# A change to a kernel

A Trainium2 kernel in Tile for eight cores. Each change is traced through the code before it is run; then its result is given, and at the end why.

## The inputs

From the reference program:

~~~python
kernel_name = 'mk_adaln_ffn_d1_seqx_r4_78fc6b'
~~~

The reference program's inputs, by name, type and shape, before any split over the cores:

~~~text
x: bfloat16 [32, 256, 256]
cond_512: bfloat16 [32, 128]
L0_cond_k_aff_w: bfloat16 [256, 128]
L0_cond_k_aff_b: bfloat16 [256]
L0_cond_k_w: bfloat16 [256, 256]
L0_cond_k_b: bfloat16 [256]
L0_cond_o_aff_w: bfloat16 [256, 128]
L0_cond_o_aff_b: bfloat16 [256]
L0_cond_o_w: bfloat16 [256, 256]
L0_cond_o_b: bfloat16 [256]
L0_ffn_router_w: bfloat16 [16, 256]
L0_ffn_gate_up_proj: bfloat16 [16, 256, 512]
L0_ffn_down_proj: bfloat16 [16, 256, 256]
L0_ffn_shared_gate_w: bfloat16 [1024, 256]
L0_ffn_shared_up_w: bfloat16 [1024, 256]
L0_ffn_shared_down_w: bfloat16 [256, 1024]
~~~

## The kernel

This version passes the check below.

~~~python
import concourse.bass as bass
from concourse import mybir
BF = mybir.dt.bfloat16
F32 = mybir.dt.float32
I32 = mybir.dt.int32
U32 = mybir.dt.uint32
ACT = mybir.ActivationFunctionType
OP = mybir.AluOpType
AX = mybir.AxisListType
PE = mybir.EngineType.PE
NB = 23
NPAIR = 12
SLOTS = NPAIR * 128
def input_shard_spec():
    cores = ("core_a", "core_b", "hbm")
    return {"x": (cores, None, None), "cond_512": (cores, None)}
def kernel(tc, ins, outs):
    nc = tc.nc
    with (
        tc.sbuf_pool(name="const", bufs=1) as cp,
        tc.sbuf_pool(name="work", bufs=1) as wp,
        tc.tile_pool(name="dram", bufs=1, space=bass.MemoryType.DRAM) as dp,
        tc.tile_pool(name="ps", bufs=8, space=bass.MemoryType.PSUM) as pp,
    ):
        _body(tc, nc, ins, outs, cp, wp, dp, pp)
def _body(tc, nc, ins, outs, cp, wp, dp, pp):
        x = ins["x"]
        out = outs[0]
        def bank(shape=(128, 512), dt=F32):
            return pp.tile(list(shape), dt, name="bank", tag="bank")
        def after(inst, prev, sync=True):
            tc.add_manual_dep(
                inst.ins,
                prev.ins.name,
                mybir.DependencyInfo(
                    mybir.DependencyClass.Sync if sync else mybir.DependencyClass.NoSync,
                    mybir.DependencyReason.DATA,
                ),
            )
        setup_pool = tc.sbuf_pool(name="setup", bufs=1)
        sp_ = setup_pool.__enter__()
        ip = sp_.tile([128, 1], I32, name="ip")
        nc.gpsimd.iota(ip[:], pattern=[[0, 1]], base=0, channel_multiplier=1)
        iff = cp.tile([128, 128], I32, name="iff")
        nc.gpsimd.iota(iff[:], pattern=[[1, 128]], base=0, channel_multiplier=0)
        pq = sp_.tile([128, 2], I32, name="pq")
        nc.vector.tensor_scalar(pq[:, 0:1], ip[:], 4, None, op0=OP.arith_shift_right)
        nc.vector.tensor_scalar(pq[:, 1:2], ip[:], 15, None, op0=OP.bitwise_and)
        fq = sp_.tile([128, 128], I32, name="fq")
        nc.vector.tensor_scalar(fq[:], iff[:], 4, None, op0=OP.arith_shift_right)
        pf = sp_.tile([128, 3], F32, name="pf")
        nc.vector.tensor_copy(pf[:, 0:1], ip[:])
        nc.vector.tensor_copy(pf[:, 1:3], pq[:])
        ff = cp.tile([128, 128], F32, name="ff")
        nc.vector.tensor_copy(ff[:], iff[:])
        fqf = sp_.tile([128, 128], F32, name="fqf")
        nc.vector.tensor_copy(fqf[:], fq[:])
        ident = cp.tile([128, 128], BF, name="ident")
        nc.vector.tensor_scalar(ident[:], ff[:], pf[:, 0:1], None, op0=OP.is_equal)
        ut = cp.tile([128, 128], BF, name="ut")
        nc.vector.tensor_scalar(ut[:], ff[:], pf[:, 0:1], None, op0=OP.is_gt)
        bdneg = cp.tile([128, 128], BF, name="bdneg")
        nc.vector.tensor_scalar(bdneg[:], fqf[:], pf[:, 1:2], -1.0, op0=OP.is_equal, op1=OP.mult)
        cmask = cp.tile([128, 8], F32, name="cmask")
        nc.vector.tensor_scalar(cmask[:], ff[:, 0:8], pf[:, 1:2], None, op0=OP.is_equal)
        cbias = cp.tile([128, 8], F32, name="cbias")
        nc.vector.tensor_scalar(cbias[:], cmask[:], 30000.0, -30000.0, op0=OP.mult, op1=OP.add)
        hmask = cp.tile([128, 16], BF, name="hmask")
        last_mask = nc.vector.tensor_scalar(hmask[:], ff[:, 0:16], pf[:, 2:3], None, op0=OP.is_equal)
        ones = cp.tile([128, 128], BF, name="ones")
        nc.vector.memset(ones[:], 1.0)
        Kb = wp.tile([128, 8, 16, 64], BF, name="Kb", tag="Kb")
        warm = sp_.tile([128, 1], F32, name="warm")
        eps = cp.tile([128, 1], F32, name="eps")
        nc.vector.memset(eps[:], 1e-8)
        nc.scalar.activation(warm[:], eps[:], ACT.Sqrt)
        cond = sp_.tile([4, 128], BF, name="cond")
        aff = sp_.tile([128, 2, 2, 128], BF, name="aff")
        w_k = sp_.tile([128, 2, 256], BF, name="w_k")
        w_kp = sp_.tile([128, 2, 256], BF, name="w_kp")
        w_o = sp_.tile([128, 2, 256], BF, name="w_o")
        rt = sp_.tile([16, 256], BF, name="rt")
        x_sb = cp.tile([128, 8, 256], BF, name="x_sb")
        affb = sp_.tile([128, 2, 2], BF, name="affb")
        bias = cp.tile([128, 2, 2], BF, name="bias")
        bkp = sp_.tile([128, 2], BF, name="bkp")
        nc.sync.dma_start(out=aff[:, 0], in_=ins["L0_cond_k_aff_w"][:, :].rearrange("(h p) s -> p h s", p=128))
        nc.scalar.dma_start(out=cond[:], in_=ins["cond_512"][:, :])
        nc.scalar.dma_start(out=aff[:, 1], in_=ins["L0_cond_o_aff_w"][:, :].rearrange("(h p) s -> p h s", p=128))
        nc.sync.dma_start(out=x_sb[:, 0:4], in_=x[0:2, :, :].rearrange("b (h p) i -> p (b h) i", p=128))
        nc.scalar.dma_start(out=affb[:, 0, :], in_=ins["L0_cond_k_aff_b"][:].rearrange("(h p) -> p h", p=128))
        for oh in range(2):
            nc.sync.dma_start(
                out=w_kp[:, oh, :],
                in_=ins["L0_cond_k_w"][oh * 128 : (oh + 1) * 128, :].rearrange("(h d) s -> d h s", d=16),
            )
        nc.scalar.dma_start(out=affb[:, 1, :], in_=ins["L0_cond_o_aff_b"][:].rearrange("(h p) -> p h", p=128))
        nc.scalar.dma_start(out=w_k[:], in_=ins["L0_cond_k_w"][:, :].rearrange("(h p) s -> p h s", p=128))
        nc.sync.dma_start(out=w_o[:], in_=ins["L0_cond_o_w"][:, :].rearrange("(h p) s -> p h s", p=128))
        nc.sync.dma_start(out=x_sb[:, 4:8], in_=x[2:4, :, :].rearrange("b (h p) i -> p (b h) i", p=128))
        nc.sync.dma_start(out=rt[:], in_=ins["L0_ffn_router_w"][:, :])
        sg = sp_.tile([128, 8, 256], BF, name="sg")
        su = sp_.tile([128, 8, 256], BF, name="su")
        sd = sp_.tile([128, 2, 1024], BF, name="sd")
        nc.sync.dma_start(out=sg[:], in_=ins["L0_ffn_shared_gate_w"][:, :].rearrange("(c p) h -> p c h", p=128))
        nc.sync.dma_start(out=su[:], in_=ins["L0_ffn_shared_up_w"][:, :].rearrange("(c p) h -> p c h", p=128))
        for n, nm in enumerate(("L0_cond_k_b", "L0_cond_o_b")):
            nc.gpsimd.dma_start(out=bias[:, n, :], in_=ins[nm][:].rearrange("(h p) -> p h", p=128))
        for oh in range(2):
            nc.gpsimd.dma_start(
                out=bkp[:, oh : oh + 1],
                in_=ins["L0_cond_k_b"][oh * 128 : (oh + 1) * 128].rearrange("(h d one) -> d h one", d=16, one=1),
            )
        nc.gpsimd.memset(Kb[:], 0.0)
        wgu = cp.tile([128, 16, 2, 512], BF, name="wgu")
        wdn = cp.tile([128, 16, 2, 256], BF, name="wdn")
        xd = dp.tile([SLOTS, 256], BF, name="xd")
        yds = [dp.tile([SLOTS, 256], BF, name=f"yd{c}") for c in range(2)]
        zero = cp.tile([128, 256], BF, name="zero")
        nc.vector.memset(zero[:], 0.0)
        def transpose_to(dst, srcs):
            b = bank((128, 1024), BF)
            n = 0
            for s in srcs:
                k = s.shape[0]
                nc.tensor.transpose(b[: s.shape[1], n : n + k], s, ident[:k, :k])
                n += k
            return b, n
        def evac(i, o, s):
            if i % 2:
                nc.scalar.copy(o, s)
            else:
                nc.vector.tensor_copy(o, s)
        affT = sp_.tile([128, 512], BF, name="affT")
        condT = sp_.tile([128, 4], BF, name="condT")
        affbf = sp_.tile([128, 2, 2], F32, name="affbf")
        b, n = transpose_to(None, [cond[:], aff[:, 0, 0], aff[:, 0, 1], aff[:, 1, 0], aff[:, 1, 1]])
        nc.vector.tensor_copy(condT[:], b[:, 0:4])
        nc.vector.tensor_copy(affT[:], b[:, 4:516])
        after(nc.vector.tensor_copy(affbf[:], affb[:]), last_mask, False)
        sty_ps = bank()
        for m in range(2):
            for ih in range(2):
                c = (m * 2 + ih) * 4
                nc.tensor.matmul(
                    sty_ps[:, c : c + 4],
                    lhsT=affT[:, (m * 2 + ih) * 128 : (m * 2 + ih + 1) * 128],
                    rhs=condT[:],
                    start=(c == 0),
                    stop=(c == 12),
                    skip_group_check=True,
                )
        sty = cp.tile([128, 2, 2, 4], F32, name="sty")
        nc.vector.tensor_tensor(
            sty[:].rearrange("p a b c -> p (a b) c"),
            sty_ps[:, 0:16].rearrange("p (a c) -> p a c", c=4),
            affbf[:].rearrange("p a b -> p (a b)").unsqueeze(2).to_broadcast([128, 4, 4]),
            op=OP.add,
        )
        sty2 = sp_.tile([128, 2, 2, 4], F32, name="sty2")
        s2 = sp_.tile([128, 2, 2, 2, 4], BF, name="s2")
        nc.vector.tensor_tensor(sty2[:], sty[:], sty[:], op=OP.mult)
        nc.vector.tensor_copy(s2[:, :, :, 0], sty2[:])
        nc.vector.tensor_tensor(s2[:, :, :, 1], sty2[:], s2[:, :, :, 0], op=OP.subtract)
        rT = sp_.tile([128, 2, 16], BF, name="rT")
        dem = cp.tile([128, 3, 2, 4], F32, name="dem")
        def setup_k(prev):
            b, n = transpose_to(None, [w_k[:, oh, ih * 128 : (ih + 1) * 128] for ih in range(2) for oh in range(2)])
            t_ = cp.tile([128, 2, 256], BF, name="wkT")
            after(nc.vector.tensor_copy(t_[:].rearrange("p a b -> p (a b)"), b[:, 0:512]), prev, False)
            pi = fq
            pp2 = sp_.tile([128, 512], F32, name="pp2", tag="wf2")
            pif, pm = pp2[:, 0:128], pp2[:, 128:256]
            nc.vector.tensor_scalar(pi[:], iff[:], 15, 3, op0=OP.bitwise_and, op1=OP.arith_shift_left)
            nc.vector.tensor_copy(pif, pi[:])
            nc.vector.tensor_tensor(pif, pif, fqf[:], op=OP.add)
            nc.vector.tensor_scalar(pm, pif, pf[:, 0:1], None, op0=OP.is_equal)
            d_ps = bank()
            nc.tensor.matmul(
                d_ps[:, 0:8], lhsT=pm, rhs=dem[:, 1].rearrange("p a b -> p (a b)"), start=True, stop=True
            )
            nc.vector.tensor_copy(dem[:, 0].rearrange("p a b -> p (a b)"), d_ps[:, 0:8])
            return t_
        def setup_weight(nm, m, wsrc, pool, fast):
            srcs = [wsrc[:, oh, ih * 128 : (ih + 1) * 128] for ih in range(2) for oh in range(2)]
            if nm == "o":
                srcs += [rt[:, 0:128], rt[:, 128:256]]
            b, n = transpose_to(None, srcs)
            t_ = pool.tile([128, 2, 256], BF, name=f"w{nm}T")
            h2 = sp_.tile([128, 2, 2, 256], BF, name=f"w{nm}2", tag="w2", bufs=2)
            f2 = sp_.tile([128, 512], F32, name=f"w{nm}f", tag="wf2")
            flat = t_[:].rearrange("p a b -> p (a b)")
            nc.vector.tensor_copy(flat, b[:, 0:512])
            if nm == "o":
                nc.vector.tensor_copy(rT[:].rearrange("p a b -> p (a b)"), b[:, 512:544])
            hi = h2[:, 0].rearrange("p a b -> p (a b)")
            lo = h2[:, 1].rearrange("p a b -> p (a b)")
            if fast:
                nc.scalar.activation(hi, flat, ACT.Square)
                nc.vector.tensor_tensor(f2[:], flat, flat, op=OP.mult)
                nc.vector.tensor_tensor(lo, f2[:], hi, op=OP.subtract)
            else:
                nc.scalar.activation(hi, flat, ACT.Square)
                nc.gpsimd.tensor_tensor(f2[:], flat, flat, op=OP.mult)
                nc.gpsimd.tensor_tensor(lo, f2[:], hi, op=OP.subtract)
            var_ps = bank()
            n = 0
            for oh in range(2):
                for ih in range(2):
                    for wl, sl in ((0, 0), (0, 1), (1, 0)):
                        nc.tensor.matmul(
                            var_ps[:, oh * 4 : oh * 4 + 4],
                            lhsT=h2[:, wl, ih, oh * 128 : (oh + 1) * 128],
                            rhs=s2[:, 0 if m < 2 else 1, ih, sl],
                            start=(n == 0),
                            stop=(n == 11),
                            skip_group_check=True,
                        )
                        n += 1
            sq = sp_.tile([128, 8], F32, name="sq", bufs=3)
            nc.scalar.activation(sq[:], var_ps[:, 0:8], ACT.Sqrt, bias=eps[:, 0:1])
            nc.vector.reciprocal(dem[:, m].rearrange("p a b -> p (a b)"), sq[:])
            if nm == "o":
                nc.scalar.activation(warm[:], sq[:, 0:1], ACT.Exp, scale=0.0)
            return t_
        vf = cp.tile([128, 2, 2], F32, name="vf")
        bkpf = cp.tile([128, 2], F32, name="bkpf")
        after(nc.vector.tensor_copy(bkpf[:], bkp[:]), last_mask, False)
        after(nc.vector.tensor_copy(vf[:], bias[:]), last_mask, False)
        sgT = cp.tile([128, 2, 8, 128], BF, name="sgT")
        suT = cp.tile([128, 2, 8, 128], BF, name="suT")
        sdT = cp.tile([128, 8, 256], BF, name="sdT")
        def shared_weights():
            i = 0
            for src, dst in ((sg, sgT), (su, suT)):
                for ih in range(2):
                    b, n = transpose_to(None, [src[:, c, ih * 128 : (ih + 1) * 128] for c in range(8)])
                    evac(i, dst[:, ih].rearrange("p a b -> p (a b)"), b[:])
                    i += 1
            for half in range(2):
                b, n = transpose_to(
                    None, [sd[:, hc, c * 128 : (c + 1) * 128] for c in range(half * 4, half * 4 + 4) for hc in range(2)]
                )
                evac(i, sdT[:, half * 4 : half * 4 + 4].rearrange("p a b -> p (a b)"), b[:])
                i += 1
        Kd = [dp.tile([2, 8, 16, 8, 64], BF, name=f"Kd{c}") for c in range(2)]
        Vd = [dp.tile([8, 2, 128, 128], BF, name=f"Vd{c}") for c in range(2)]
        Ad = [dp.tile([8, 256, 128], BF, name=f"Ad{c}") for c in range(2)]
        hT = cp.tile([128, 2, 1024], BF, name="hT")
        rev = cp.tile([128, 16], F32, name="rev")
        nc.vector.tensor_scalar(rev[:], ff[:, 0:16], -1.0, 16.0, op0=OP.mult, op1=OP.add)
        thr = cp.tile([128, 7], F32, name="thr")
        nc.vector.tensor_scalar(thr[:], ff[:, 0:7], 64.0, 64.0, op0=OP.mult, op1=OP.add)
        e64 = cp.tile([128, 16], F32, name="e64")
        nc.vector.tensor_scalar(e64[:], ff[:, 0:16], 64.0, None, op0=OP.mult)
        c960 = cp.tile([128, 16], F32, name="c960")
        nc.vector.tensor_scalar(c960[:], ff[:, 0:16], -64.0, 960.0, op0=OP.mult, op1=OP.add)
        def project_x(c):
            xh = wp.tile([128, 2, 512], BF, name="xh")
            xl = wp.tile([128, 2, 512], BF, name="xl")
            tbs = []
            for ih in range(2):
                tb = bank((128, 1024), BF)
                for t in range(4):
                    nc.tensor.transpose(
                        tb[:, t * 128 : (t + 1) * 128], x_sb[:, c * 4 + t, ih * 128 : (ih + 1) * 128], ident[:]
                    )
                tbs.append(tb)
            for ih in range(2):
                for b2 in range(2):
                    sl = slice(b2 * 256, (b2 + 1) * 256)
                    s = sty[:, 0, ih, c * 2 + b2 : c * 2 + b2 + 1]
                    nc.scalar.activation(xh[:, ih, sl], tbs[ih][:, sl], ACT.Copy, scale=s)
            return xh, xl, tbs
        def project_k(c, xh):
            Ks = wp.tile([128, 2, 8, 64], BF, name="Ks")
            for oh in range(2):
                kp = bank()
                for ih in range(2):
                    nc.tensor.matmul(kp[:], lhsT=wkTp[:, ih, oh * 128 : (oh + 1) * 128], rhs=xh[:, ih], start=(ih == 0), stop=(ih == 1))
                for b2 in range(2):
                    bb = c * 2 + b2
                    src = kp[:, b2 * 256 : (b2 + 1) * 256].rearrange("p (t g) -> p t g", t=4)
                    dst = Ks[:, oh, b2 * 4 : b2 * 4 + 4]
                    sc, bi = dem[:, 1, oh, bb : bb + 1], bkpf[:, oh : oh + 1]
                    if b2:
                        last = nc.vector.tensor_scalar(dst, src, sc, bi, op0=OP.mult, op1=OP.add)
                    else:
                        nc.scalar.activation(dst, src, ACT.Identity, scale=sc, bias=bi)
                nc.sync.dma_start(
                    out=Kd[c][oh].rearrange("t d h g -> (d h) t g"), in_=Ks[:, oh]
                )
            return last
        def load_kp(c):
            Kp = wp.tile([128, 2, 8, 64], BF, name="Kp", bufs=2)
            nc.sync.dma_start(
                out=Kp[:].rearrange("p o h g -> p o (h g)"), in_=Kd[c][:].rearrange("o t d h g -> (t d) o (h g)")
            )
            return Kp
        def project_v(c, xh, xl, tbs):
            for ih in range(2):
                for b2 in range(2):
                    sl = slice(b2 * 256, (b2 + 1) * 256)
                    s = sty[:, 0, ih, c * 2 + b2 : c * 2 + b2 + 1]
                    nc.vector.scalar_tensor_tensor(
                        xl[:, ih, sl], tbs[ih][:, sl], s, xh[:, ih, sl], op0=OP.mult, op1=OP.subtract
                    )
            Vs = wp.tile([128, 2, 8, 2, 64], BF, name="Vs", bufs=2)
            for oh in range(2):
                vp = bank()
                k = 0
                for ih in range(2):
                    for xx in (xh, xl):
                        vm = nc.tensor.matmul(
                            vp[:], lhsT=wkT[:, ih, oh * 128 : (oh + 1) * 128], rhs=xx[:, ih], start=(k == 0), stop=(k == 3)
                        )
                        if c:
                            after(vm, chain["mm"], False)
                        k += 1
                src = [vp[:, b2 * 256 : (b2 + 1) * 256].rearrange("p (t g) -> p t g", t=4) for b2 in range(2)]
                hi = [Vs[:, oh, b2 * 4 : b2 * 4 + 4, 0] for b2 in range(2)]
                vfl = wp.tile([128, 2, 4, 64], F32, name="vfl")
                for b2 in range(2):
                    bb = c * 2 + b2
                    d = nc.vector.tensor_scalar(
                        vfl[:, b2], src[b2], dem[:, 0, oh, bb : bb + 1], vf[:, 0, oh : oh + 1], op0=OP.mult, op1=OP.add
                    )
                    if c:
                        after(d, chain["qb"], False)
                for b2 in range(2):
                    bb = c * 2 + b2
                    nc.scalar.activation(
                        hi[b2], src[b2], ACT.Identity, scale=dem[:, 0, oh, bb : bb + 1], bias=vf[:, 0, oh : oh + 1]
                    )
                    nc.gpsimd.tensor_tensor(Vs[:, oh, b2 * 4 : b2 * 4 + 4, 1], vfl[:, b2], hi[b2], op=OP.subtract)
                nc.gpsimd.dma_start(
                    out=Vd[c][:, oh].rearrange("t p g -> p t g"), in_=Vs[:, oh].rearrange("p t l g -> p t (l g)")
                )
        def load_vt(c):
            Vt = wp.tile([128, 17, 2, 64], BF, name="Vt", tag="Vt", bufs=2)
            nc.vector.memset(Vt[:, 16], 1.0)
            nc.gpsimd.dma_start(
                out=Vt[:, 0:16].rearrange("p d l g -> p (d l g)"),
                in_=Vd[c][:].rearrange("t o (h d) g -> (t o h) (d g)", h=8),
            )
            return Vt
        def load_kb(c):
            for t in range(8):
                (nc.sync if t < 5 or c else nc.gpsimd).dma_start(
                    out=Kb[t * 16 : (t + 1) * 16, t].rearrange("p (o h) g -> p o (h g)", o=2),
                    in_=Kd[c][:, t].rearrange("o d h g -> d o (h g)"),
                )
        chain = {}
        def attend_s(c, Kp):
            Qb = wp.tile([128, 64, 8, 16], BF, name="Qb", tag="big", bufs=2)
            Kr = Kp[:].rearrange("p o h g -> p (o h) g")
            Kbv = Kb[:].rearrange("p t j g -> p (t j) g")
            m = wp.tile([128, 64], BF, name="m")
            me = wp.tile([128, 64, 16], BF, name="me")
            Q = wp.tile([128, 64, 16], BF, name="Q")
            sps = []
            for h in range(2):
                sp = bank()
                for g in range(32):
                    nc.tensor.matmul(
                        sp[:, g * 16 : (g + 1) * 16],
                        lhsT=Kbv[:, :, h * 32 + g],
                        rhs=Kr[:, :, h * 32 + g],
                        start=(g == 0),
                        stop=(g == 31),
                        skip_group_check=True,
                    )
                sps.append(sp)
            prev = None
            for h in range(2):
                sp = sps[h]
                gs = slice(h * 32, (h + 1) * 32)
                red = nc.vector.tensor_reduce(
                    m[:, gs], sp[:].rearrange("p (g i) -> p g i", i=16), axis=AX.X, op=OP.max
                )
                if prev is not None:
                    after(red, prev, False)
                prev = nc.vector.tensor_tensor(
                    me[:, gs],
                    m[:, gs].unsqueeze(2).to_broadcast([128, 32, 16]),
                    hmask[:].unsqueeze(1).to_broadcast([128, 32, 16]),
                    op=OP.mult,
                )
                mm = nc.tensor.matmul(
                    sp[:],
                    lhsT=bdneg[:],
                    rhs=me[:, gs].rearrange("p g i -> p (g i)"),
                    start=False,
                    stop=True,
                    skip_group_check=True,
                )
                nc.scalar.activation(
                    Q[:, gs].rearrange("p g i -> p (g i)"), sp[:], ACT.Exp, scale=0.25
                )
                for t in (7, 6):
                    nc.scalar.activation(
                        Qb[:, gs, t], sp[:].rearrange("p (g i) -> p g i", i=16), ACT.Exp, scale=0.25, bias=cbias[:, t : t + 1]
                    )
            for h in range(2):
                gs = slice(h * 32, (h + 1) * 32)
                nc.gpsimd.tensor_scalar(Qb[:, gs, 5], Q[:, gs], cmask[:, 5:6], None, op0=OP.mult)
                for t in range(5):
                    d = nc.vector.tensor_scalar(Qb[:, gs, t], Q[:, gs], cmask[:, t : t + 1], None, op0=OP.mult)
                    if t == 0:
                        after(d, prev, False)
            chain["mm"], chain["qb"] = mm, d
            return Qb
        def attend_av(c, Qb, Vt):
            At = wp.tile([128, 16, 2, 64], BF, name="At", bufs=2)
            for g0, gn in ((0, 22), (22, 21), (43, 21)):
                ap_ = bank()
                for g in range(gn):
                    o = g * 17
                    q = Qb[:, g0 + g].rearrange("p t i -> p (t i)")
                    nc.tensor.matmul(
                        ap_[:, o : o + 17], lhsT=q, rhs=Vt[:, :, 0, g0 + g],
                        start=(g == 0), stop=False, skip_group_check=True,
                    )
                    nc.tensor.matmul(
                        ap_[:, o : o + 16], lhsT=q, rhs=Vt[:, 0:16, 1, g0 + g],
                        start=False, stop=(g == gn - 1), skip_group_check=True,
                    )
                av = ap_[:, 0 : gn * 17].rearrange("p (g d) -> p g d", d=17)
                rz = wp.tile([128, 22], F32, name="rz", bufs=2)
                nc.vector.reciprocal(rz[:, 0:gn], av[:, :, 16])
                Af = wp.tile([128, 16, 22], F32, name="Af", bufs=2)
                nc.vector.tensor_tensor(
                    Af[:, :, 0:gn],
                    av[:, :, 0:16].rearrange("p g d -> p d g"),
                    rz[:, 0:gn].unsqueeze(1).to_broadcast([128, 16, gn]),
                    op=OP.mult,
                )
                nc.scalar.copy(At[:, :, 0, g0 : g0 + gn], Af[:, :, 0:gn])
                nc.vector.tensor_tensor(
                    At[:, :, 1, g0 : g0 + gn], Af[:, :, 0:gn], At[:, :, 0, g0 : g0 + gn], op=OP.subtract
                )
            nc.sync.dma_start(
                out=Ad[c][:].rearrange("t (i d) g -> (t i) (d g)", i=16), in_=At[:].rearrange("p d l g -> p (d l g)")
            )
            piece()
            AT = [wp.tile([128, 2, 8, 64], BF, name=f"AT{hh}", bufs=2) for hh in range(2)]
            for hl in range(2):
                for hh in range(2):
                    nc.sync.dma_start(
                        out=AT[hh][:, hl],
                        in_=Ad[c][:, hh * 128 : (hh + 1) * 128, hl * 64 : (hl + 1) * 64].rearrange("t p g -> p t g"),
                    )
            return AT
        def hidden_h(c, AT):
            for oh in range(2):
                hp = bank()
                for b2 in range(2):
                    bb = c * 2 + b2
                    for hh in range(2):
                        nc.tensor.matmul(
                            hp[:, b2 * 256 : (b2 + 1) * 256],
                            lhsT=woS[:, bb, hh, oh * 128 : (oh + 1) * 128],
                            rhs=AT[hh][:, 0, b2 * 4 : b2 * 4 + 4, :],
                            start=(b2 == 0 and hh == 0),
                            stop=(b2 == 1 and hh == 1),
                            skip_group_check=True,
                        )
                for b2 in range(2):
                    bb = c * 2 + b2
                    dst = hT[:, oh, c * 512 + b2 * 256 : c * 512 + (b2 + 1) * 256]
                    src = hp[:, b2 * 256 : (b2 + 1) * 256]
                    sc, bi = dem[:, 2, oh, bb : bb + 1], vf[:, 1, oh : oh + 1]
                    if b2:
                        nc.vector.tensor_scalar(dst, src, sc, bi, op0=OP.mult, op1=OP.add)
                    else:
                        nc.scalar.activation(dst, src, ACT.Identity, scale=sc, bias=bi)
        def hidden_r(c, AT):
            lp = bank()
            for t in range(4):
                bb = c * 2 + t // 2
                n = 0
                for hh in range(2):
                    for al, rl in ((0, 0), (0, 1), (1, 0)):
                        nc.tensor.matmul(
                            lp[:, t * 16 : (t + 1) * 16],
                            lhsT=AT[hh][:, al, 2 * t : 2 * t + 2, :].rearrange("p t g -> p (t g)"),
                            rhs=RW[:, hh, bb, rl],
                            start=(t == 0 and n == 0),
                            stop=False,
                            skip_group_check=True,
                        )
                        n += 1
                for hl in range(2):
                    nc.tensor.matmul(
                        lp[:, t * 16 : (t + 1) * 16],
                        lhsT=ones[0:1, :],
                        rhs=lbr[:, hl],
                        start=False,
                        stop=(t == 3 and hl == 1),
                        skip_group_check=True,
                    )
            L = lp[:, 0:64].rearrange("p (t e) -> p t e", e=16)
            mx = wp.tile([128, 4], F32, name="mx")
            nc.vector.tensor_reduce(mx[:], L, axis=AX.X, op=OP.max)
            eq = wp.tile([128, 4, 16], F32, name="eq")
            for t in range(4):
                nc.vector.scalar_tensor_tensor(
                    eq[:, t], L[:, t], mx[:, t : t + 1], rev[:], op0=OP.is_equal, op1=OP.mult
                )
            idr = wp.tile([128, 4], F32, name="idr")
            nc.vector.tensor_reduce(idr[:], eq[:], axis=AX.X, op=OP.max)
            th = wp.tile([128, 4], F32, name="th")
            nc.scalar.activation(th[:], mx[:], ACT.Tanh, scale=0.5)
            oneh = wp.tile([128, 4, 16], BF, name="oneh")
            nc.vector.tensor_tensor(
                oneh[:],
                rev[:].unsqueeze(1).to_broadcast([128, 4, 16]),
                idr[:].unsqueeze(2).to_broadcast([128, 4, 16]),
                op=OP.is_equal,
            )
            yield
            rp = bank()
            nc.tensor.matmul(
                rp[:, 0:64], lhsT=ut[:], rhs=oneh[:].rearrange("p t e -> p (t e)"), start=True, stop=False, skip_group_check=True
            )
            for t in range(3):
                nc.tensor.matmul(
                    rp[:, (t + 1) * 16 : 64],
                    lhsT=ones[:],
                    rhs=oneh[:, t : t + 1].to_broadcast([128, 3 - t, 16]),
                    start=False,
                    stop=False,
                    skip_group_check=True,
                )
            for t in range(4):
                nc.tensor.matmul(
                    rp[:, 64:80], lhsT=ones[:], rhs=oneh[:, t], start=False, stop=(t == 3), skip_group_check=True
                )
            sc = wp.tile([128, 4], F32, name="sc")
            nc.vector.tensor_scalar(sc[:], th[:], 0.5, 0.5, op0=OP.mult, op1=OP.add)
            xsS = wp.tile([128, 4, 256], BF, name="xsS", tag="me")
            tb = bank((128, 1024), BF)
            for t in range(4):
                for oh in range(2):
                    nc.tensor.transpose(
                        tb[:, t * 256 + oh * 128 : t * 256 + (oh + 1) * 128],
                        hT[:, oh, c * 512 + t * 128 : c * 512 + (t + 1) * 128],
                        ident[:],
                    )
            for t in range(4):
                if t % 2:
                    nc.vector.tensor_scalar(xsS[:, t], tb[:, t * 256 : (t + 1) * 256], sc[:, t : t + 1], None, op0=OP.mult)
                else:
                    nc.scalar.activation(xsS[:, t], tb[:, t * 256 : (t + 1) * 256], ACT.Copy, scale=sc[:, t : t + 1])
            novx = wp.tile([128, 16, 7], F32, name="novx")
            nc.vector.tensor_tensor(
                novx[:],
                rp[:, 64:80].unsqueeze(2).to_broadcast([128, 16, 7]),
                thr[:].unsqueeze(1).to_broadcast([128, 16, 7]),
                op=OP.is_gt,
            )
            nov = wp.tile([128, 16], F32, name="nov")
            nc.vector.tensor_reduce(nov[:], novx[:], axis=AX.X, op=OP.add)
            rpe = wp.tile([128, 4, 16], F32, name="rpe")
            rpv = rp[:, 0:64].rearrange("p (t e) -> p t e", e=16)
            nc.vector.tensor_tensor(rpe[:], rpv, e64[:].unsqueeze(1).to_broadcast([128, 4, 16]), op=OP.add)
            inc = wp.tile([128, 16], F32, name="inc")
            nc.vector.tensor_tensor_scan(inc[:], nov[:], nov[:], 0.0, op0=OP.add, op1=OP.bypass)
            ovd = wp.tile([128, 16], F32, name="ovd")
            nc.vector.tensor_tensor(ovd[:], inc[:], nov[:], op=OP.subtract)
            nc.vector.scalar_tensor_tensor(ovd[:], ovd[:], 64.0, c960[:], op0=OP.mult, op1=OP.add)
            osel = wp.tile([128, 4, 16], F32, name="osel")
            nc.vector.scalar_tensor_tensor(
                osel[:], rpv, 64.0, ovd[:].unsqueeze(1).to_broadcast([128, 4, 16]), op0=OP.is_ge, op1=OP.mult
            )
            nc.vector.tensor_tensor(osel[:], osel[:], rpe[:], op=OP.add)
            nc.vector.tensor_tensor(osel[:], osel[:], oneh[:], op=OP.mult)
            slot = wp.tile([128, 4], U32, name="slot", bufs=2)
            with nc.allow_low_precision(reason="one nonzero small integer per row"):
                chain["slot"] = nc.vector.tensor_reduce(slot[:], osel[:], axis=AX.X, op=OP.add)
            scat = []
            for t in range(4):
                d = nc.gpsimd.indirect_dma_start(
                    out=xd[:, :],
                    out_offset=bass.IndirectOffsetOnAxis(ap=slot[:, t : t + 1], axis=0),
                    in_=xsS[:, t],
                    in_offset=None,
                )
                for p in scat:
                    tc.declare_no_dep(d.ins, p.ins, reason="distinct slots")
                scat.append(d)
            ovx = wp.tile([1, 7, 16], F32, name="ovx")
            nc.vector.tensor_tensor(
                ovx[:],
                inc[0:1].unsqueeze(1).to_broadcast([1, 7, 16]),
                ff[0:1, 0:7].unsqueeze(2).to_broadcast([1, 7, 16]),
                op=OP.is_le,
            )
            ove = wp.tile([1, 7], F32, name="ove")
            nc.vector.tensor_reduce(ove[:], ovx[:], axis=AX.X, op=OP.add)
            ovi = wp.tile([1, 7], I32, name="ovi", bufs=2)
            nc.vector.tensor_scalar(ovi[:], ove[:], 15.0, None, op0=OP.min)
            xb = qp.tile([128, NPAIR, 256], BF, name="xb")
            for q in range(3):
                d = nc.gpsimd.dma_start(
                    out=xb[:, q * 4 : q * 4 + 4],
                    in_=xd[q * 512 : (q + 1) * 512, :].rearrange("(n p) h -> p n h", p=128),
                )
                for s in scat:
                    after(d, s)
            yield xb, slot, ovi
        def shared(c):
            a = qp.tile([128, 8, 512], BF, name="a", tag="a")
            for f in range(8):
                gp = bank()
                up = bank()
                for src, ps in ((sgT, gp), (suT, up)):
                    for ih in range(2):
                        nc.tensor.matmul(
                            ps[:], lhsT=src[:, ih, f], rhs=hT[:, ih, c * 512 : (c + 1) * 512], start=(ih == 0), stop=(ih == 1)
                        )
                s = qp.tile([128, 512], BF, name="sil", bufs=2)
                nc.scalar.activation(s[:], gp[:], ACT.Silu)
                mu = nc.vector.tensor_tensor(a[:, f], up[:], s[:], op=OP.mult)
                if f == 3:
                    sl = yield
                if f == 4:
                    after(mu, sl, False)
            shr = wp.tile([128, 4, 256], F32, name="shr", tag="At", bufs=2)
            for t in range(0, 4, 2):
                dp_ = bank()
                for t2 in range(2):
                    for f in range(8):
                        nc.tensor.matmul(
                            dp_[:, t2 * 256 : (t2 + 1) * 256],
                            lhsT=a[:, f, (t + t2) * 128 : (t + t2 + 1) * 128],
                            rhs=sdT[:, f],
                            start=(t2 == 0 and f == 0),
                            stop=(t2 == 1 and f == 7),
                            skip_group_check=True,
                        )
                nc.vector.tensor_tensor(
                    shr[:, t : t + 2],
                    dp_[:].rearrange("p (a b) -> p a b", a=2),
                    x_sb[:, c * 4 + t : c * 4 + t + 2],
                    op=OP.add,
                )
            yield shr
        def shared_tail(c, pre, mine, h, aa, ygs):
            a = aa[:, h]
            o = c * 512 + h * 256
            for f in range(8):
                gp = bank()
                for k, src in enumerate((sgT, suT)):
                    for ih in range(2):
                        nc.tensor.matmul(
                            gp[:, k * 256 : (k + 1) * 256],
                            lhsT=src[:, ih, f],
                            rhs=hT[:, ih, o : o + 256],
                            start=(k == 0 and ih == 0),
                            stop=(k == 1 and ih == 1),
                            skip_group_check=True,
                        )
                s = qp.tile([128, 512], BF, name="sil", bufs=2)
                nc.scalar.activation(s[:, 0:256], gp[:, 0:256], ACT.Silu)
                nc.vector.tensor_tensor(a[:, f], gp[:, 256:512], s[:, 0:256], op=OP.mult)
            for t in range(h * 2, h * 2 + 2):
                nc.vector.tensor_tensor(pre[:, t], x_sb[:, c * 4 + t], ygs[t], op=OP.add)
            dp_ = bank()
            for t2 in range(2):
                for f in range(8):
                    nc.tensor.matmul(
                        dp_[:, t2 * 256 : (t2 + 1) * 256],
                        lhsT=a[:, f, t2 * 128 : (t2 + 1) * 128],
                        rhs=sdT[:, f],
                        start=(t2 == 0 and f == 0),
                        stop=(t2 == 1 and f == 7),
                        skip_group_check=True,
                    )
            nc.vector.tensor_tensor(
                mine[:, h * 2 : h * 2 + 2],
                dp_[:].rearrange("p (a b) -> p a b", a=2),
                pre[:, h * 2 : h * 2 + 2],
                op=OP.add,
            )
        def stage(c, ovi):
            a = wp.tile([128, 8, 16, 64], BF, name=f"wst{c}", tag="Kb")
            flat = a[:].rearrange("p a b c -> p (a b c)")
            views = [flat[:, k * 1536 : (k + 1) * 1536] for k in range(5)]
            for k in range(2):
                b = wp.tile([128, 17, 2, 64], BF, name=f"wsu{c}{k}", tag="Vt", bufs=2)
                views.append(b[:].rearrange("p a b c -> p (a b c)")[:, 0:1536])
            res = []
            for k in range(NB - 16):
                eng, et = (nc.gpsimd, mybir.EngineType.Pool) if k % 2 else (nc.vector, mybir.EngineType.DVE)
                e = nc.values_load(ovi[0:1, k : k + 1], engines=[et], min_val=0, max_val=15)
                gu = views[k][:, 0:1024].rearrange("p (k f) -> p k f", k=2)
                dn = views[k][:, 1024:1536].rearrange("p (k f) -> p k f", k=2)
                eng.tensor_copy(views[k][:, 0:1024].unsqueeze(1), wgu[:, bass.ds(e, 1)].rearrange("p e k f -> p e (k f)"))
                eng.tensor_copy(views[k][:, 1024:1536].unsqueeze(1), wdn[:, bass.ds(e, 1)].rearrange("p e k f -> p e (k f)"))
                res.append((gu, dn))
            return res
        def experts(c, xb, slot, ovi):
            st = stage(c, ovi)
            yd = yds[c]
            xTs = {}
            acts = {}
            ybs = {}
            def wg(k, kh, f0):
                return wgu[:, k, kh, f0 : f0 + 128] if k < 16 else st[k - 16][0][:, kh, f0 : f0 + 128]
            def wd(k, fh):
                return wdn[:, k, fh] if k < 16 else st[k - 16][1][:, fh]
            def flip(h):
                tb = bank((128, 1024), BF)
                for kh in range(2):
                    for j in range(4):
                        o = kh * 512 + j * 128
                        nc.tensor.transpose(tb[:, o : o + 128], xb[:, h * 4 + j, kh * 128 : (kh + 1) * 128], ident[:])
                xT = wp.tile([128, 2, 512], BF, name="xT", tag="xh" if h % 2 == 0 else "xl")
                flat = xT[:].rearrange("p a b -> p (a b)")
                if h % 2 == 0:
                    nc.scalar.copy(flat, tb[:])
                else:
                    nc.vector.tensor_copy(flat, tb[:])
                xTs[h] = xT
            def gate_up(q):
                xT = xTs[q // 2]
                n = min(4, NB - q * 4)
                gb = bank()
                ub = bank()
                for ps, half in ((gb, 0), (ub, 1)):
                    for j in range(n):
                        for fh in range(2):
                            for kh in range(2):
                                o = (q % 2) * 256 + j * 64
                                nc.tensor.matmul(
                                    ps[:, fh * 256 + j * 64 : fh * 256 + (j + 1) * 64],
                                    lhsT=wg(q * 4 + j, kh, half * 256 + fh * 128),
                                    rhs=xT[:, kh, o : o + 64],
                                    start=(fh == 0 and j == 0 and kh == 0),
                                    stop=(fh == 1 and j == n - 1 and kh == 1),
                                    skip_group_check=True,
                                )
                nn = n * 64
                s = qp.tile([128, 2, 256], BF, name="esil", bufs=2)
                nc.scalar.activation(
                    s[:, :, 0:nn], gb[:].rearrange("p (f n) -> p f n", f=2)[:, :, 0:nn], ACT.Silu
                )
                a = qp.tile([128, 2, 256], BF, name="ea", bufs=2)
                nc.vector.tensor_tensor(
                    a[:, :, 0:nn], ub[:].rearrange("p (f n) -> p f n", f=2)[:, :, 0:nn], s[:, :, 0:nn], op=OP.mult
                )
                acts[q] = a
            def down(q):
                a = acts[q]
                n = min(4, NB - q * 4)
                yp = bank()
                for j in range(n):
                    for fh in range(2):
                        nc.tensor.matmul(
                            yp[(j % 2) * 64 : (j % 2) * 64 + 64, (j // 2) * 256 : (j // 2 + 1) * 256],
                            lhsT=a[:, fh, j * 64 : (j + 1) * 64],
                            rhs=wd(q * 4 + j, fh),
                            start=(j // 2 == 0 and fh == 0),
                            stop=(j >= n - 2 and fh == 1),
                            skip_group_check=True,
                        )
                if q % 2 == 0:
                    ybs[q // 2] = qp.tile([128, 4, 256], BF, name="yb", bufs=2)
                yb = ybs[q // 2]
                o = (q % 2) * 2
                dst = yb[:, o : o + 2].rearrange("p a b -> p (a b)")
                eng = (nc.vector.tensor_copy, nc.scalar.copy)[q % 2]
                if n == 4:
                    eng(dst, yp[:])
                else:
                    nc.vector.tensor_copy(yb[:, o], yp[:, 0:256])
                    nc.scalar.copy(yb[0:64, o + 1], yp[0:64, 256:512])
                if q % 2 == 1:
                    r0 = (q // 2) * 512
                    if n == 4:
                        nc.sync.dma_start(out=yd[r0 : r0 + 512, :].rearrange("(n p) h -> p n h", p=128), in_=yb[:])
                    else:
                        nc.sync.dma_start(out=yd[r0 : r0 + 384, :].rearrange("(n p) h -> p n h", p=128), in_=yb[:, 0:3])
                        nc.sync.dma_start(out=yd[r0 + 384 : r0 + 448, :], in_=yb[0:64, 3])
            flip(0)
            flip(1)
            gate_up(0)
            for q in range(NPAIR // 2 - 1):
                if q == 0:
                    gate_up(1)
                else:
                    if q == 1:
                        flip(2)
                    gate_up(q + 1)
                down(q)
            down(NPAIR // 2 - 1)
        def combine(c, slot, base, dst):
            ygs = [gather(c, slot, t) for t in range(4)]
            for t in range(4):
                nc.vector.tensor_tensor(dst[:, t], base[:, t], ygs[t], op=OP.add)
        def gather(c, slot, t):
                yg = qp.tile([128, 256], BF, name="yg", bufs=4)
                chain["yg"] = nc.gpsimd.indirect_dma_start(
                    out=yg[:],
                    out_offset=None,
                    in_=yds[c][0 : NB * 64, :],
                    in_offset=bass.IndirectOffsetOnAxis(ap=slot[:, t : t + 1], axis=0),
                )
                return yg[:]
        def load_sd():
            nc.sync.dma_start(out=sd[:], in_=ins["L0_ffn_shared_down_w"][:, :].rearrange("(c p) f -> p c f", p=128))
        def load_gu(e):
            nc.sync.dma_start(
                out=wgu[:, e : e + 2], in_=ins["L0_ffn_gate_up_proj"][e : e + 2].rearrange("e (k p) f -> p (e k) f", p=128)
            )
        def load_dn(e):
            nc.sync.dma_start(
                out=wdn[:, e : e + 4], in_=ins["L0_ffn_down_proj"][e : e + 4].rearrange("e (k p) f -> p (e k) f", p=128)
            )
        def fill(h):
            r = slice(h * 768, (h + 1) * 768)
            nc.sync.dma_start(
                out=xd[r, :].rearrange("(p n) h -> p n h", n=6),
                in_=zero[:].unsqueeze(1).to_broadcast([128, 6, 256]),
            )
        bulk = [lambda: load_sd(), lambda: load_gu(0), lambda: load_dn(0), lambda: load_gu(2), lambda: load_gu(4)]
        bulk += [lambda: load_dn(4), lambda: fill(0), lambda: load_gu(6), lambda: fill(1), lambda: load_gu(8)]
        bulk += [lambda: load_dn(8), lambda: load_gu(10), lambda: load_dn(12), lambda: load_gu(12), lambda: load_gu(14)]
        bulk.reverse()
        def piece():
            if bulk:
                bulk.pop()()
        sp_order = tc.manual_schedule(engines={mybir.EngineType.SP})
        sp_order.__enter__()
        for _ in range(3):
            piece()
        x0 = project_x(0)
        wkTp = setup_weight("p", 1, w_kp, cp, True)
        kev = project_k(0, x0[0])
        piece()
        Kp0 = load_kp(0)
        load_kb(0)
        piece()
        wkT = setup_k(kev)
        woT = setup_weight("o", 2, w_o, sp_, False)
        project_v(0, *x0)
        piece()
        Vt0 = load_vt(0)
        x1 = project_x(1)
        project_k(1, x1[0])
        Kp1 = load_kp(1)
        Q0 = attend_s(0, Kp0)
        load_kb(1)
        project_v(1, *x1)
        piece()
        Vt1 = load_vt(1)
        shared_weights()
        A0 = attend_av(0, Q0, Vt0)
        for _ in range(5):
            piece()
        woS = cp.tile([128, 4, 2, 256], BF, name="woS")
        for bb in range(4):
            for hh in range(2):
                nc.vector.tensor_scalar(woS[:, bb, hh], woT[:, hh], sty[:, 1, hh, bb : bb + 1], None, op0=OP.mult)
        rdf = sp_.tile([128, 2, 4, 16], F32, name="rdf")
        rdh = sp_.tile([128, 2, 2, 64], BF, name="rdh")
        for oh in range(2):
            for bb in range(4):
                nc.vector.tensor_scalar(rdf[:, oh, bb], rT[:, oh], dem[:, 2, oh, bb : bb + 1], None, op0=OP.mult)
            f = rdf[:, oh].rearrange("p a b -> p (a b)")
            nc.vector.tensor_copy(rdh[:, oh, 0], f)
            nc.vector.tensor_tensor(rdh[:, oh, 1], f, rdh[:, oh, 0], op=OP.subtract)
        RW = cp.tile([128, 2, 4, 2, 16], BF, name="RW")
        RWf = sp_.tile([128, 2, 4, 16], F32, name="RWf")
        rw_ps = bank()
        for hh in range(2):
            for k, (oh, hl) in enumerate(((0, 0), (0, 1), (1, 0), (1, 1))):
                nc.tensor.matmul(
                    rw_ps[:, hh * 64 : (hh + 1) * 64],
                    lhsT=w_o[:, oh, hh * 128 : (hh + 1) * 128],
                    rhs=rdh[:, oh, hl],
                    start=(hh == 0 and k == 0),
                    stop=(hh == 1 and k == 3),
                    skip_group_check=True,
                )
        for hh in range(2):
            for bb in range(4):
                c = hh * 64 + bb * 16
                nc.vector.tensor_scalar(RWf[:, hh, bb], rw_ps[:, c : c + 16], sty[:, 1, hh, bb : bb + 1], None, op0=OP.mult)
            nc.vector.tensor_copy(RW[:, hh, :, 0], RWf[:, hh])
            nc.vector.tensor_tensor(RW[:, hh, :, 1], RWf[:, hh], RW[:, hh, :, 0], op=OP.subtract)
        lb_ps = bank()
        for oh in range(2):
            nc.tensor.matmul(
                lb_ps[0:1, 0:16], lhsT=bias[:, 1, oh : oh + 1], rhs=rT[:, oh], start=(oh == 0), stop=(oh == 1)
            )
        lbr = cp.tile([1, 2, 16], BF, name="lbr")
        lbf = sp_.tile([1, 16], F32, name="lbf")
        nc.vector.tensor_copy(lbf[:], lb_ps[0:1, 0:16])
        nc.vector.tensor_copy(lbr[:, 0], lbf[:])
        nc.vector.tensor_tensor(lbr[:, 1], lbf[:], lbr[:, 0], op=OP.subtract)
        Q1 = attend_s(1, Kp1)
        wsil = cp.tile([128, 1], BF, name="wsil")
        nc.scalar.activation(wsil[:], Q1[:, 63, 7, 0:1], ACT.Silu)
        setup_pool.__exit__(None, None, None)
        post_pool = tc.sbuf_pool(name="post", bufs=1, reuse_waits="tile")
        qp = post_pool.__enter__()
        hidden_h(0, A0)
        A1 = attend_av(1, Q1, Vt1)
        while bulk:
            piece()
        sp_order.__exit__(None, None, None)
        r0 = hidden_r(0, A0)
        s0 = shared(0)
        next(r0)
        next(s0)
        d0 = next(r0)
        shr0 = s0.send(chain["slot"])
        hidden_h(1, A1)
        r1 = hidden_r(1, A1)
        next(r1)
        d1 = next(r1)
        experts(0, *d0)
        mine0 = wp.tile([128, 4, 256], BF, name="mine0", tag="AT0", bufs=2)
        combine(0, d0[1], shr0, mine0)
        every = [wp.tile([128, 8, 1024], BF, name=f"every{c}", tag="big", bufs=2) for c in range(2)]
        ev1 = every[1][:].rearrange("p r (h f) -> p r h f", h=2)
        of = out[:, :, :].rearrange("(r c b) (h p) i -> c p r (b h) i", r=8, c=2, p=128)
        with tc.collective(
            replica_groups=[list(range(8))], shared_outs=[every[0][:], ev1[:, :, 0], ev1[:, :, 1]], sems=3
        ) as cc:
            def bcast(dst, src, sem):
                cc.remote_dma_broadcast_einops(dst, src, remote_sem=sem, repeat="R p f -> S p R f")
            def stores(c, dst, ts, sem, engs):
                cc.wait_inc(sem, 16, acquire=[dst])
                ev = dst.rearrange("p r (t i) -> p r t i", i=256)
                for k, t in enumerate(ts):
                    d = engs[k % len(engs)].dma_start(out=of[c][:, :, t], in_=ev[:, :, k])
                    if c == 0 and k:
                        after(d, chain["yg"])
            bcast(every[0][:], mine0[:].rearrange("p a b -> p (a b)"), cc.sems[0])
            experts(1, *d1)
            pre = wp.tile([128, 4, 256], F32, name="pre", tag="At", bufs=2)
            ygs = [gather(1, d1[1], t) for t in range(4)]
            stores(0, every[0][:], (0, 1, 2, 3), cc.sems[0], (nc.sync,))
            mine1 = wp.tile([128, 4, 256], BF, name="mine1", tag="AT1", bufs=2)
            aa = qp.tile([128, 2, 8, 256], BF, name="aa", tag="a")
            for h in range(2):
                shared_tail(1, pre, mine1, h, aa, ygs)
                bcast(ev1[:, :, h], mine1[:, h * 2 : h * 2 + 2].rearrange("p a b -> p (a b)"), cc.sems[1 + h])
            for h in range(2):
                stores(1, ev1[:, :, h], (h * 2, h * 2 + 1), cc.sems[1 + h], (nc.sync, nc.scalar))
        post_pool.__exit__(None, None, None)
~~~

## The check

Each version is built for the chip and then run in the instruction-level simulator with its race detector on. The run must end, and the outputs must be finite and agree with the reference within bounds. A version can fail by a data race, a semaphore race, a deadlock, NaN or inf, wrong values, a read of memory that it has not written, or a refusal by the build. The simulator fills memory that was never written with NaN and refuses most reads of bytes that still belong to an earlier tile. Tile gives a tile its slot at its first write; tiles of one tag take their slots in the order in which the code first writes them, while other ready work may be reordered; a deadlock over slots is found when the kernel is built. The race detector takes semaphore waits and drains, with what follows from them, as order. Queue order serves between TensorE's matmuls and transposes, except in the row-tile case below; on another engine it does not order a compute instruction's write after an earlier compute instruction's read, whatever the distance. It also counts as data races, when nothing orders them, two engines on one PSUM bank and 32-partition quadrant, reads included; two matmuls from different row tiles of one tiling mode into one bank and quadrant; and two Pool instructions in which different Q7 cores both read or both write the same 16 partitions, the cores being counted from each operand's start partition. A wait on an engine's compute instruction covers its earlier compute instructions. Most reads of SBUF or PSUM bytes last written under another tensor's name are refused, padding included.

## Change 1, to the kernel above

~~~diff
--- before.py
+++ after.py
@@ -1,5 +1,6 @@
 import concourse.bass as bass
 from concourse import mybir
+from concourse.libnrt import PhysicalAddress, get_dma_mask_from_physical, logical_to_physical_core_id
 BF = mybir.dt.bfloat16
 F32 = mybir.dt.float32
 I32 = mybir.dt.int32
@@ -930,25 +931,41 @@
         with tc.collective(
             replica_groups=[list(range(8))], shared_outs=[every[0][:], ev1[:, :, 0], ev1[:, :, 1]], sems=3
         ) as cc:
-            def bcast(dst, src, sem):
-                cc.remote_dma_broadcast_einops(dst, src, remote_sem=sem, repeat="R p f -> S p R f")
-            def stores(c, dst, ts, sem, engs):
-                cc.wait_inc(sem, 16, acquire=[dst])
-                ev = dst.rearrange("p r (t i) -> p r t i", i=256)
-                for k, t in enumerate(ts):
-                    d = engs[k % len(engs)].dma_start(out=of[c][:, :, t], in_=ev[:, :, k])
-                    if c == 0 and k:
-                        after(d, chain["yg"])
-            bcast(every[0][:], mine0[:].rearrange("p a b -> p (a b)"), cc.sems[0])
+            def core_of(logical, node):
+                return logical_to_physical_core_id(logical, node, trn_type="TRN2")
             experts(1, *d1)
             pre = wp.tile([128, 4, 256], F32, name="pre", tag="At", bufs=2)
             ygs = [gather(1, d1[1], t) for t in range(4)]
-            stores(0, every[0][:], (0, 1, 2, 3), cc.sems[0], (nc.sync,))
             mine1 = wp.tile([128, 4, 256], BF, name="mine1", tag="AT1", bufs=2)
             aa = qp.tile([128, 2, 8, 256], BF, name="aa", tag="a")
             for h in range(2):
                 shared_tail(1, pre, mine1, h, aa, ygs)
-                bcast(ev1[:, :, h], mine1[:, h * 2 : h * 2 + 2].rearrange("p a b -> p (a b)"), cc.sems[1 + h])
-            for h in range(2):
-                stores(1, ev1[:, :, h], (h * 2, h * 2 + 1), cc.sems[1 + h], (nc.sync, nc.scalar))
+            parts = [(every[0][:], mine0[:])] + [(ev1[:, :, h], mine1[:, h * 2 : h * 2 + 2]) for h in range(2)]
+            for arm in tc.SwitchCoreId([mybir.EngineType.Pool, mybir.EngineType.SP, mybir.EngineType.Activation], n=256):
+                rank = arm.logical % 8
+                first = arm.logical - rank
+                root = core_of(first, arm.node_id_4)
+                pa = PhysicalAddress.from_phys(root)
+                mask = get_dma_mask_from_physical(arm.pa.phys, root)
+                for (dst, src), sem in zip(parts, cc.sems):
+                    cc.remote_dma(
+                        dst[:, rank],
+                        src.rearrange("p a b -> p (a b)"),
+                        remote_sem=sem,
+                        pid=pa.pnc,
+                        routing_id=pa.rid,
+                        dma_engine_mask=mask,
+                    )
+                if rank == 0:
+                    total = sum(
+                        get_dma_mask_from_physical(core_of(first + r, arm.node_id_4), root).bit_count() for r in range(8)
+                    )
+                    for (dst, src), sem in zip(parts, cc.sems):
+                        cc.wait_inc(sem, total, acquire=[dst])
+                    for k, (dst, src) in enumerate(parts):
+                        ev = dst.rearrange("p r (t i) -> p r t i", i=256)
+                        t0 = (0, 0, 2)[k]
+                        for t in range(ev.shape[2]):
+                            eng = nc.scalar if t % 2 and k else nc.sync
+                            eng.dma_start(out=of[min(k, 1)][:, :, t0 + t], in_=ev[:, :, t])
         post_pool.__exit__(None, None, None)
~~~

### Trace

1. Hunks in order.
 - The import adds `PhysicalAddress`, `get_dma_mask_from_physical` and `logical_to_physical_core_id`.
 - `bcast` and `stores` go; `core_of` replaces them. With them go the three broadcasts, `wait_inc(sem, 16, ...)` on every core, and `after(d, chain["yg"])`.
 - `experts(1, *d1)`, `pre`, `ygs`, `mine1`, `aa` and the `shared_tail` loop stay in the same order, without sends between them.
 - `parts` pairs `every[0]`/`mine0` and the two halves of `ev1`/`mine1`.
 - A `SwitchCoreId` over Pool, SP and Activation holds three `cc.remote_dma` per core. Under `rank == 0` it also holds three waits and the stores into `of`.

2. Shapes of the sends. `every[0][:]` is [128, 8, 1024], so `dst[:, rank]` is [128, 1024]; `mine0[:]` is [128, 4, 256], flattened to 1024. For h = 0 and 1, `ev1[:, :, h]` is [128, 8, 512] and `dst[:, rank]` is [128, 512]; `mine1[:, 0:2]` and `mine1[:, 2:4]` flatten to 512. All are BF in SBUF, and partitions come from dim 0. Rank 0 fills row 0, rank 3 row 3, rank 7 row 7. No row is named twice, so the root's rows are complete and disjoint.

3. Source lifetimes. `mine0` is now read after `experts(1, ...)` instead of before. Does anything reuse its bytes? Its tag is `AT0` with `bufs=2`: the earlier tiles are `AT0` of call 0 and of call 1, and `mine0` is the third. No later tile has that tag. `mine1` is likewise third under `AT1`. `shared_tail` writes `mine1` halves 0 and 1 before the switch, and Tile's access history orders those VectorE writes before the sends. No overwritten source is found.

4. `pre` has tag `At` with `bufs=2`. The tiles in order are `At` of call 0, `At` of call 1, `shr0` and `pre`. `hidden_r` and `shared(0)` are unchanged, `shr0` is consumed by `combine(0, ...)`, and `pre` takes the slot of the second `At`, whose reader is the DMA into `Ad[1]`. The order of these tiles' own accesses is unchanged. `every` takes the two `big` slots after `Qb` 0 and 1, as before. The growth in SBUF is zero, so no sum is needed.

5. Semaphore arithmetic. The passing code waited for 16 on a semaphore raised by eight broadcasters. The new wait is `total`, the sum over r = 0..7 of `get_dma_mask_from_physical(core_of(first + r, ...), root).bit_count()`. Each sender passes `get_dma_mask_from_physical(arm.pa.phys, root)`: the same function towards the same root. If rank r's mask has m_r bits and each engine posts one, as the Trainium skill's DMA page describes for a completion count, the root receives m_0 + ... + m_7, which equals `total`. With m_r = 2 that is 16, agreeing with the old constant. The printed lines do not show the mask values. Could one send's count meet another's wait? `zip(parts, cc.sems)` gives each part its own of three semaphores, and each wait needs the whole sum. An intermediate count therefore does not release a read.

6. Could the waits hang? The root's own three sends precede its waits in the arm. The other seven arms have no wait on the root's arrivals. They send only, so no cycle among cores appears in the printed lines. The internals of `cc.remote_dma`'s ready handshake are not shown. `shared_outs` still names all three destinations, which lets the collective know the buffers. No DMA transpose is in this kernel, so the hang of crossbar transposes beside remote writes does not arise.

7. Stores on the root. For k = 0, `ev` is [128, 8, 4, 256]; t = 0..3 store to `of[0][:, :, 0..3]`, all from SP because `t % 2 and k` is 0. For k = 1, t = 0 goes from SP to `of[1][:, :, 0]` and t = 1 from Activation to `of[1][:, :, 1]`. For k = 2, `t0` is 2, giving indices 2 and 3. That covers both c and all four t, each with all eight r, so the root's `out` is complete and no element is written twice. The dropped `after(d, chain["yg"])` only delayed stores behind a gather; the gathers write `yg` and share no bytes with `out`. Each read follows `wait_inc(..., acquire=[dst])`.

8. What do the other seven cores write to `out`? Before, `stores` ran with no rank condition: each core held all eight rows in its `every` and wrote all of `out`. `of = out[...].rearrange("(r c b) ...", r=8, c=2, ...)` covers 32 batches on every core. Now the store sits under `if rank == 0:`. With rank = 1, a middle arm 4, or the last arm 7, the arm holds three sends and ends. A search for another writer of `out` finds none: `outs[0]` is used only through `of`.

9. Does the root's write serve those cores? The remote sends target the root's `every`, in SBUF, and the store uses the root's own `out` handle. Is `out` one buffer for all eight? In the passing code every core stored to all elements with no ordering between cores. On a single buffer that would be eight unordered writers to each byte, while on per-core buffers it is clean. The passing code also paid for a broadcast to fill every core. `input_shard_spec` names only inputs, so nothing declares the result as living on one core. The evidence favours one full `out` per core. On cores 1 to 7 it is then never written, and the simulator fills unwritten memory with NaN.

10. Does the reading in step 9 hold for certain? Which cores' outputs are compared is not in the printed lines. Should only the first core's count, step 7 shows that output complete, and no other fault was found. The switch with `n=256` unrolls many arms; the Trainium skill does not say whether that is a limit, so no refusal can be derived.

11. Weighing. Shapes, counts, slots and order on the root close. The remaining fault is certain on every schedule if each core's output is checked: seven outputs stay unwritten and come back as NaN. For a pass, the riskiest access is the root's read of `every`, closed by `cc.wait_inc(sem, total, acquire=[dst])`. The forecast is NaN in the outputs of the non-root cores, with real doubt over which outputs are compared.

Verdict before the run: it produces NaN or inf (chance of passing: 37 in 100).

### Result

The version passed the check.

## Why change 1 passed

A near version read memory that it had not written, or went out of bounds:

~~~text
concourse.bass_interp.WorkerFailure: Worker process crashed during simulation: 7 (exit code 1)
Worker 7 raised RuntimeError: Attempt to read data for sbuf tensor every0_1876 (id: 189) accessed memory that's potentially conflicting with
- Qb_417 (line 356, id: 79)
~~~

From that version to this one:

~~~diff
--- before.py
+++ after.py
@@ -942,5 +942,5 @@
                 shared_tail(1, pre, mine1, h, aa, ygs)
             parts = [(every[0][:], mine0[:])] + [(ev1[:, :, h], mine1[:, h * 2 : h * 2 + 2]) for h in range(2)]
-            for arm in tc.SwitchCoreId([mybir.EngineType.Pool], n=256):
+            for arm in tc.SwitchCoreId([mybir.EngineType.Pool, mybir.EngineType.SP, mybir.EngineType.Activation], n=256):
                 rank = arm.logical % 8
                 first = arm.logical - rank
@@ -963,9 +963,9 @@
                     for (dst, src), sem in zip(parts, cc.sems):
                         cc.wait_inc(sem, total, acquire=[dst])
-            for k, (dst, src) in enumerate(parts):
-                ev = dst.rearrange("p r (t i) -> p r t i", i=256)
-                t0 = (0, 0, 2)[k]
-                for t in range(ev.shape[2]):
-                    eng = nc.scalar if t % 2 else nc.sync
-                    eng.dma_start(out=of[min(k, 1)][:, :, t0 + t], in_=ev[:, :, t])
+                    for k, (dst, src) in enumerate(parts):
+                        ev = dst.rearrange("p r (t i) -> p r t i", i=256)
+                        t0 = (0, 0, 2)[k]
+                        for t in range(ev.shape[2]):
+                            eng = nc.scalar if t % 2 and k else nc.sync
+                            eng.dma_start(out=of[min(k, 1)][:, :, t0 + t], in_=ev[:, :, t])
         post_pool.__exit__(None, None, None)
~~~

The place most likely to break is a store from `every` on a core that received nothing. Every `cc.remote_dma` in the change targets the root, so only rank 0 has its rows `dst[:, 0]` to `dst[:, 7]` filled. The line that keeps this right is `if rank == 0:`, with the store loop now inside it.

In the near version that loop stood after the arms and ran on all cores. The join after the arms pads the count on a core whose arm announced none, so worker 7's store was not held for arrivals that never come. Worker 7 then read `every0`. Both `every` tiles carry `tag="big"`, the tag of `Qb`, and no send had written worker 7's copy. The message names exactly that pair: `every0_1876` against `Qb_417`. The rule is the check's refusal of bytes that still belong to an earlier tile.

The new arms also list SP and Activation, the engines that issue the moved stores. The engine choice changed too (`t % 2 and k`), which puts the first part's stores all on SP; the message does not concern it.

On the root, `wait_inc(sem, total, acquire=[dst])` executes nothing itself. It makes the root's later reads of `dst` wait for the summed count of eight senders, and each part has its own semaphore. The eight stores cover both halves and all four `t`.

The pass shows that seven cores without a store are accepted. That only the root's output is compared is likely; no line printed says so.

On a chip. No chip run of this version is shown, and a pass in the simulator leaves that open.

The trace in hindsight. The forecast in step 11 went wrong. Step 9 says "The evidence favours one full `out` per core" and that on cores 1 to 7 it "is then never written"; the pass refutes neither, but step 11 turned them into NaN. A buffer that nobody writes or reads is no failure by itself; the assumption was that each core's copy is compared. Step 10 saw that this was open, yet the forecast rested on it. What the printed code does show is that `rank == 0` guards both the waits and the stores, so no printed line on another core reads its `every` or `out`.

Step 8 asked only what the seven cores write. It should also have asked what they would read: their `every` receives no row, so the guard prevents a stale read. Step 6 treats `wait_inc` as a wait placed after the root's sends; here it executes nothing itself and makes the root's later reads of `dst` wait for the count. The counts in steps 2, 5 and 7 hold: `total` sums the same masks that the senders pass, whatever their printed-nowhere values, and eight stores are issued. The 16 in step 5 is only its example with two bits per mask.

To carry over. When a broadcast becomes a send to one root, check that every read of the receive buffer sits under the root's condition, since the other cores' copies still belong to the tag's earlier tile. Do not count an unwritten output on the other cores as a fault without a line or rule that says it is compared.
